# A change to a kernel

A Trainium2 kernel in raw Bass for eight cores. Each change is traced through the code before it is run; then its result is given, and at the end why.

## The inputs

From the reference program:

~~~python
kernel_name = 'mk_macaron_d1_jaxref_1024_d0da2c'
~~~

The reference program's inputs, by name, type and shape, before any split over the cores:

~~~text
L0_attn_hidden_states: float32 [8, 4096, 1024]
L0_attn_w_q: float32 [1024, 1024]
L0_attn_w_k: float32 [1024, 1024]
L0_attn_w_v: float32 [1024, 1024]
L0_attn_w_o: float32 [1024, 1024]
L0_attn_gate: float32 [1]
L0_attn_memory: float32 [1024, 1024]
L0_attn_memory_norm: float32 [1024]
L0_ffn_cn_w1: float32 [1024, 1024]
L0_ffn_cn_b1: float32 [1024]
L0_ffn_cn_w2: float32 [1024, 512]
L0_ffn_cn_b2: float32 [512]
L0_ffn_cn_w3: float32 [512, 256]
L0_ffn_cn_b3: float32 [256]
L0_ffn_cn_w4: float32 [256, 1]
L0_ffn_cn_b4: float32 [1]
L0_ffn_gc_w1: float32 [1024, 512]
L0_ffn_gc_b1: float32 [512]
L0_ffn_gc_w2: float32 [512, 256]
L0_ffn_gc_b2: float32 [256]
L0_ffn_gc_w3: float32 [256, 1]
L0_ffn_gc_b3: float32 [1]
L0_ffn_adaptive_range: float32 [1]
~~~

## The kernel

This version passes the check below. Parts that the changes do not touch are left out, as marked.

~~~python
import numpy as np
from contextlib import ExitStack
import concourse.bass as bass
import concourse.mybir as mybir
from concourse.bass_utils import run_bass_kernel_spmd
F32 = mybir.dt.float32
BF16 = mybir.dt.bfloat16
AF = mybir.ActivationFunctionType
ALU = mybir.AluOpType
AX = mybir.AxisListType
D = 1024
SEQ = 4096
DT = 8
T = 512
NB = SEQ // T
NTT = 4
LN_EPS = 1e-5
EPS = 1e-6
P_B1, P_B2, P_B3, P_GB1, P_GB2, P_MN, P_W4, P_GW3 = 0, 8, 12, 14, 18, 20, 28, 30
# ... lines 20 to 25 left out
FILL_FIRST = [(0, 0, 0), (2, 2, 5), (2, 3, 0)]
FOLD_ONLY = [(1, 1, 3), (1, 1, 3), (3, 3, 0)]
FOLD_MORE = [(3, 2, 0), (3, 2, 0), (3, 3, 0)]
VALUES = [(1, 1, 1), (1, 1, 1), (1, 1, 0)]
# ... lines 30 to 35 stand in the diff
P_SUMS = {4 * b + 7: b for b in range(2, NB - 1)}
P_LAST = 10
QK_ORDER = ["qk"] + ["kq"] * (NB - 1)
def qk_index(which, b, et):
# ... lines 40 to 42 left out
def part(table, k, place, first=0):
    first += sum(sum(f) for f in table[:k]) + sum(table[k][:place])
# ... lines 45 to 65 left out
    def up(self, key, by=1):
        self.n += by
        self.counts[key] = self.n
        return self.sem, by
    def at(self, key):
        if self.final:
            return self.sem, self.counts[key]
        return self.sem, self.counts.get(key, 1)
    def now(self):
        return self.sem, self.n
class Banks:
# ... lines 77 to 80 left out
    def take(self, key):
        self.slots[key] = (self.n % 8, self.n // 8)
        self.n += 1
        return self.slots[key]
    def at(self, key):
        if self.final:
            return self.slots[key]
        return self.slots.get(key, (0, 0))
# ... lines 89 to 92 left out
def emit(plan, final):
# ... lines 94 to 96 left out
    def din(name, shape):
        return nc.dram_tensor(name, shape, F32, kind="ExternalInput").ap()
# ... lines 99 to 115 left out
    x1_d = nc.dram_tensor("x1_d", [SEQ, D], F32, kind="Internal").ap()
    x2_d = nc.dram_tensor("x2_d", [SEQ, D], F32, kind="Internal").ap()
    top = [1152]
    def sb(name, shape, dt, off=None):
        n = int(np.prod(shape[1:])) * (4 if dt == F32 else 2)
        if off is None:
            off = top[0]
            top[0] += -(-n // 32) * 32
        return nc.alloc_sbuf_tensor_at(name, shape, dt, offset=off), off
    w1, _ = sb("w1", [128, DT, D], BF16)
    w2, _ = sb("w2", [128, DT, 512], BF16)
    w3, _ = sb("w3", [128, 4, 256], BF16)
    w4r, _ = sb("w4r", [128, 2, 128], BF16)
    gw3r, _ = sb("gw3r", [128, 2, 128], BF16)
    wq_sb, xa = sb("wq_sb", [128, DT, D], BF16)
    wk_sb, _ = sb("wk_sb", [128, DT, D], BF16)
    wvo, _ = sb("wvo", [128, DT, D], BF16)
    wmo, xa3 = sb("wmo", [128, DT, D], BF16)
    x0_ring, _ = sb("x0_ring", [128, 8, D], F32, xa + 16384)
    wv_st, _ = sb("wv_st", [128, DT, D], BF16, xa)
    wo_st, _ = sb("wo_st", [128, DT, D], BF16, xa + 16384)
    mem_st, _ = sb("mem_st", [128, DT, D], BF16, xa)
    gw1a, _ = sb("gw1a", [128, DT, 512], BF16, xa)
    gw2a, _ = sb("gw2a", [128, 4, 256], BF16, xa + 8192)
    u_x, _ = sb("u_x", [128, DT, T], BF16, xa3)
    v_x, _ = sb("v_x", [128, DT, T], BF16, xa3 + 8192)
    gw1c, _ = sb("gw1c", [128, DT, 512], BF16, xa + 16384)
    gw2c, _ = sb("gw2c", [128, 4, 256], BF16, xa + 16384 + 8192)
    s_f, sf = sb("s_f", [128, DT, D], F32)
    s_bf, sbf = sb("s_bf", [128, DT, D], BF16)
    u_a, _ = sb("u_a", [128, 2, DT, T], BF16, sf)
    v_a, _ = sb("v_a", [128, 2, DT, T], BF16, sf + 16384)
    u_c, _ = sb("u_c", [128, 2, DT, T], BF16, sf)
    v_c, _ = sb("v_c", [128, 2, DT, T], BF16, sf + 16384)
    p1_a, _ = sb("p1_a", [128, DT, T], BF16, sbf)
    h1_a, _ = sb("h1_a", [128, DT, T], BF16, sbf + 8192)
    p1_c, _ = sb("p1_c", [128, DT, T], BF16, sbf)
    h1_c, _ = sb("h1_c", [128, DT, T], BF16, sbf + 8192)
    xt, _ = sb("xt", [128, 2, DT, T], BF16)
    xr, xro = sb("xr", [128, 4, D], F32)
    xtok, _ = sb("xtok", [128, NTT, D], BF16)
    xtok_b, _ = sb("xtok_b", [128, NTT, D], BF16, xro)
    r0 = top[0]
    top[0] += 40960
    ffn = {}
    for ph in "AC":
        ffn[ph] = dict(
            w1n=sb("w1n_" + ph, [128, 4, D], BF16, r0 if ph == "A" else xa)[0],
            h2=sb("h2_" + ph, [128, 4, T], BF16, r0 + 16384)[0],
            h3=sb("h3_" + ph, [128, 2, T], BF16, r0 + 20480)[0],
            ctr=sb("ctr_" + ph, [128, 12, 32], F32, r0 + 22528)[0],
            kt=sb("kt_" + ph, [128, 2, T], F32, r0 + 32768 if ph == "A" else xa + 8192)[0],
            xs=sb("xs_" + ph, [128, 4, T], BF16, r0 + 36864 if ph == "A" else xa + 12288)[0],
            cbf=sb("cbf_" + ph, [128, T], BF16, r0 + 30720)[0],
            th=sb("th_" + ph, [128, 3, T], F32, r0 + 24576)[0])
    tq_a, _ = sb("tq_a", [128, 2, D], F32, r0 + 8192)
    tq_7, _ = sb("tq_7", [128, NTT, D], F32, sf)
# ... lines 173 to 178 stand in the diff
    sq, _ = sb("sq", [128, DT, T], BF16, r0 + 24576)
    a_t, _ = sb("a_t", [128, 1280], BF16, r0 + 32768)
    ebuf, _ = sb("ebuf", [128, 2, T], BF16, r0 + 36864)
    zmn, _ = sb("zmn", [128, DT, 2], BF16, r0 + 38912)
    A_OFF = [0, 512, 896, 1152]
    idb, _ = sb("idb", [128, 128], BF16)
    mask, _ = sb("mask", [128, T], BF16)
    onesz, _ = sb("onesz", [128, 128], BF16)
    pack, _ = sb("pack", [128, P_N], F32)
    ones32, _ = sb("ones32", [128, 128], F32, r0 + 24576)
    iota_a, _ = sb("iota_a", [128, 128], F32, r0 + 28672)
    iota_b, _ = sb("iota_b", [128, 128], F32, r0 + 29696)
    half, _ = sb("half", [128, 2], F32)
    misc, _ = sb("misc", [128, 16], F32)
    b4h, gb3h, kap, ar7 = (misc[:, i:i + 1] for i in range(4))
    tg, omg, gact, mnp = (misc[:, i:i + 1] for i in range(4, 8))
    c0 = {"A": misc[:, 8:9], "C": misc[:, 9:10]}
    gtan = {"A": misc[:, 10:11], "C": misc[:, 11:12]}
    gsig, actv = misc[:, 12:13], misc[:, 13:14]
    bnq, _ = sb("bnq", [128, 2, NTT, 4, 6], F32)
    mv, _ = sb("mv", [128, 2, NTT, 2], F32)
    st_r, _ = sb("st_r", [128, 32], F32)
    st_nm, _ = sb("st_nm", [128, 32], F32)
    st_nmr, _ = sb("st_nmr", [128, 32], F32)
    st_hr, _ = sb("st_hr", [128, 32], F32)
    st_ir, _ = sb("st_ir", [128, 32], F32, r0 + 24064)
    st_q, _ = sb("st_q", [128, 32], F32, r0 + 24192)
    st_mup, _ = sb("st_mup", [128, 32], F32, r0 + 24320)
    tmp, _ = sb("tmp", [128, 12, 4], F32)
    qsum, _ = sb("qsum", [128, NTT, 4], F32)
    ck, _ = sb("ck", [128, 3, NTT], F32, r0 + 24448)
    tk, _ = sb("tk", [128, 2, 8, NTT], F32)
    rlm, _ = sb("rlm", [128, 2, 2, NTT], F32, r0 + 35840)
    macc, _ = sb("macc", [128, DT, NB], F32)
    msum, _ = sb("msum", [128, DT], F32, r0 + 31744)
    m_bf, _ = sb("m_bf", [128, DT], BF16, r0 + 31776)
    h1g, _ = sb("h1g", [128, 4], BF16, r0 + 31808)
    h2g, _ = sb("h2g", [128, 2], BF16, r0 + 31840)
    zacc, _ = sb("zacc", [128, DT], F32, r0 + 35904)
    zf, _ = sb("zf", [128, DT], F32, r0 + 35936)
    assert top[0] <= 229344, top[0]
    ps = nc.alloc_psum_tensor("ps", [128, 8, 512], F32)
    def sem(name):
        return st.enter_context(nc.semaphore(name))
    def sig(name):
        return Signal(sem(name), plan.setdefault(name, {}), final)
    bank_full = [sem(f"bank_full{i}") for i in range(8)]
    bank_free = [sem(f"bank_free{i}") for i in range(8)]
    banks = Banks(plan.setdefault("banks", {}), final)
# ... lines 228 to 233 stand in the diff
    xn2_st = [sig(f"xn2_st{i}") for i in range(4)]
    xn3_st = [sig(f"xn3_st{i}") for i in range(4)]
    sk_st = sig("sk_st")
# ... lines 237 to 254 left out
    mul_ok = sig("mul_ok")
    pre_ok = sig("pre_ok")
    turn_ok = sig("turn_ok")
    h1_ok = sig("h1_ok")
    ctr_ok = sig("ctr_ok")
    tok_ok = sig("tok_ok")
    norm_ok = sig("norm_ok")
    x_ok = sig("x_ok")
    xs_ok = sig("xs_ok")
    tq_ok = sig("tq_ok")
    zinit_ok = sig("zinit_ok")
    msum_ok = sig("msum_ok")
    c0_ok = sig("c0_ok")
    e_ok = sig("e_ok")
# ... lines 269 to 274 stand in the diff
        return tq_7[:, tt, :] if b == NB - 1 else tq_a[:, tt % 2, :]
    def uv_buffers(ph, b):
        return ffn[ph]["u"][SLOT[ph][b]], ffn[ph]["v"][SLOT[ph][b]]
    def xtok_tile(ph, b, tt):
        return (xtok_b if ph == "P" and b % 2 == 1 else xtok)[:, tt, :]
    def xt_item(ph, b):
# ... lines 281 to 286 stand in the diff
        bk, use = banks.at(key)
        return bank_full[bk], use + 1
    def freed_at(key):
        bk, use = banks.at(key)
        return bank_free[bk], use + 1
    def tensor_program(te):
        def take(key):
            bk, use = banks.take(key)
            if use:
                te.wait_ge(bank_free[bk], use)
            return bk
        def transposes(ph, b):
            for bk2 in range(4):
# ... lines 300 to 309 left out
                i.then_inc(bank_full[bk], 1)
# ... lines 311 to 334 left out
        def layer2(ph, b, k):
            bks = [take(("L2", ph, b, k, et)) for et in range(4)]
# ... lines 337 to 347 left out
        def layer3(ph, b, k):
            bks = [take(("L3", ph, b, k, et)) for et in range(2)]
# ... lines 350 to 387 left out
        def fold_group(which, g):
            src = wv_st if which == "v" else mem_st
# ... lines 390 to 455 left out
        def memory_out(b, tt, eh):
# ... lines 457 to 466 left out
            i.then_inc(bank_full[bk], 1)
        def local_out(b, tt, eh):
# ... lines 469 to 482 left out
            i.then_inc(bank_full[bk], 1)
        def state_group(b, g):
# ... lines 485 to 492 left out
            i.then_inc(bank_full[bk], 1)
        def filler(ph, b, k, place):
            for kind, which, g in fillers(ph, b, k, place):
                if kind == "UV":
                    uv_group(ph, which, g)
                elif kind == "F":
# ... lines 499 to 501 left out
        def cycle(ph, b, k):
            layer2(ph, b, k)
            filler(ph, b, k, 0)
            layer3(ph, b, k)
# ... lines 506 to 511 stand in the diff
                  start=True, stop=True).then_inc(bank_full[bk], 1)
        transposes("P", 0)
        token_sums("P", 0)
# ... lines 515 to 563 left out
                    state_group(b, g)
        for g in range(NG):
            uv_group("C", 0, g)
            if g == 11:
# ... lines 568 to 576 stand in the diff
            if ph == "A" and b > 0:
                s.wait_ge(*xn2_st[tt].at(b - 1))
            elif ph == "A":
                s.wait_ge(*xn1_st[tt].at(4 * (NB - 2) + tt))
                s.wait_ge(*full_at(("M", "P", NB - 2)))
            elif ph == "B":
                s.wait_ge(*(xn3_st[tt].at(b - 1) if b > 0 else xn2_st[tt].at(NB - 1)))
                if b > 0 and tt == 0:
                    s.wait_ge(*full_at(("M", "B", b - 1)))
            elif b >= 2:
                s.wait_ge(*full_at(("M", "P", b - 2)))
                if b >= 4:
                    s.wait_ge(*xn1_st[i % 8].at(i - 8))
            if ph == "P":
                s.wait_ge(*x0_ld[i % 8].at(i))
                s.wait_ge(*stat_ok.at(i // 2))
                src, scale, bias = x0_ring[:, i % 8, :], st_r[:, i:i + 1], st_nmr[:, i:i + 1]
            elif ph == "A":
                s.wait_ge(*norm_ok.at(b))
                s.wait_ge(*x_ok.at((ph, i)))
                src, scale, bias = (xr[:, tt, :], tk[:, b % 2, 5, tt:tt + 1],
                                    tk[:, b % 2, 6, tt:tt + 1])
            else:
                s.wait_ge(*nrm_ok.at((b, tt)))
                src, scale, bias = xr[:, tt, :], st_r[:, i:i + 1], st_nmr[:, i:i + 1]
            s.activation(out=xtok_tile(ph, b, tt), in_=src, func=AF.Identity, scale=scale,
                         bias=bias).then_inc(*xn_ok.up((ph, b, tt)))
        def transposed(b):
            for bk2 in range(2):
                bk, use = banks.at(("T", "P", b, bk2))
                s.wait_ge(bank_full[bk], use + 1)
                s.activation(out=pair(xt[:, b], bk2),
                             in_=ps[:, bk, :].bitcast(BF16).rearrange("p (a t) -> p a t", a=2),
                             func=AF.Copy).then_inc(bank_free[bk], 1)
# ... lines 611 to 622 left out
        def spread(ph, b, tt):
            x, t, sc = xr[:, tt, :], spread_buffer(ph, b, tt), tk[:, b % 2]
            s.wait_ge(*tok_ok.at((ph, b)))
            s.wait_ge(*xr_ld[tt].at(xr_item(ph, 4 * b + tt)))
            if ph == "A" and b < NB - 1:
                if 4 * b + tt >= 2:
                    s.wait_ge(*x_ok.at((ph, 4 * b + tt - 2)))
            elif ph == "C" and b > 0:
                s.wait_ge(*x_ok.at((ph, 4 * b + tt - 4)))
            for q, src, m, a in ((0, 2, 1, 3), (1, 3, 2, 4), (2, 0, 2, 4), (3, 1, 1, 3)):
                i = s.activation(out=t[:, q * 256:(q + 1) * 256],
                                 in_=x[:, src * 256:(src + 1) * 256], func=AF.Identity,
                                 scale=sc[:, m, tt:tt + 1], bias=sc[:, a, tt:tt + 1])
            i.then_inc(*tq_ok.up((ph, b, tt)))
        def gelu1(ph, b, k, p):
            if k == 0:
                s.wait_ge(*freed_at(("UV", ph, b, 3 * (2 * p + 1) + 1)))
                src = pair(uv_buffers(ph, b)[0], p)
            else:
                s.wait_ge(*pre_ok.at((ph, b, k, p)))
                src = pair(ffn[ph]["p1"], p)
# ... lines 644 to 647 left out
        def gelu2(ph, b, k):
            for et in range(4):
                bk, use = banks.at(("L2", ph, b, k, et))
                s.wait_ge(bank_full[bk], use + 1)
                s.activation(out=ffn[ph]["h2"][:, et, :], in_=ps[:, bk, :], func=AF.Gelu,
                             bias=pack[:, P_B2 + et:P_B2 + et + 1]).then_inc(bank_free[bk], 1)
        def gelu3(ph, b, k):
            for et in range(2):
                bk, use = banks.at(("L3", ph, b, k, et))
                s.wait_ge(bank_full[bk], use + 1)
                s.activation(out=ffn[ph]["h3"][:, et, :], in_=ps[:, bk, :], func=AF.Gelu,
                             bias=pack[:, P_B3 + et:P_B3 + et + 1]).then_inc(bank_free[bk], 1)
        def tanh4(ph, b, k):
# ... lines 661 to 664 left out
            s.activation(out=ffn[ph]["th"][:, k, :], in_=ps[:, bk, :], func=AF.Tanh, scale=0.5,
                         bias=b4h).then_inc(bank_free[bk], 1)
        def gnet(ph, layer):
            bk, use = banks.at(("G", ph, layer))
            s.wait_ge(bank_full[bk], use + 1)
            if layer == 1:
                for et in range(4):
                    i = s.activation(out=h1g[:, et:et + 1], in_=ps[:, bk, et:et + 1], func=AF.Gelu,
                                     bias=pack[:, P_GB1 + et:P_GB1 + et + 1])
            elif layer == 2:
                for et in range(2):
                    i = s.activation(out=h2g[:, et:et + 1], in_=ps[:, bk, et:et + 1], func=AF.Gelu,
                                     bias=pack[:, P_GB2 + et:P_GB2 + et + 1])
            else:
                i = s.activation(out=gtan[ph], in_=ps[:, bk, 0:1], func=AF.Tanh, scale=0.5,
                                 bias=gb3h)
            i.then_inc(bank_free[bk], 1)
        def fold_group(which, g):
# ... lines 683 to 685 left out
            s.wait_ge(bank_full[bk], use + 1)
            dst = wvo if which == "v" else wmo
            s.activation(out=dst[:, g // 2, 0:T], in_=ps[:, bk, :],
                         func=AF.Copy).then_inc(bank_free[bk], 1)
        def value_group(b, g):
            bk, use = banks.at(("VO", b, g))
            s.wait_ge(bank_full[bk], use + 1)
            s.activation(out=v_sb[:, g // 2, (g % 2) * T:(g % 2 + 1) * T], in_=ps[:, bk, :],
                         func=AF.Copy).then_inc(bank_free[bk], 1)
# ... lines 695 to 702 left out
        def cycle(ph, b, k):
# ... lines 704 to 725 left out
            if b > 0 and k < 2:
                spread(ph, b - 1, 2 * k)
            if b > 0 and k == 2:
# ... lines 729 to 734 stand in the diff
            if n >= 2:
                s.wait_ge(*freed_at(qk_key(n - 2)))
            s.wait_ge(bank_full[bk], use + 1)
            s.activation(out=ebuf[:, n % 2, :], in_=ps[:, bk, :],
                         func=AF.Exp).then_inc(*e_ok.up(n))
        def state_group(b, g):
            dt, eh = g // 2, g % 2
            s.wait_ge(*freed_at(("S", b, g)))
            if b > 0 and g == 0:
                s.wait_ge(*full_at(("PL", b, NTT - 1, 1)))
# ... lines 745 to 747 left out
        s.wait_ge(*const_ld.at("pack"))
        s.activation(out=tg, in_=pack[:, P_GATE:P_GATE + 1], func=AF.Tanh,
                     scale=0.5).then_inc(*gate_ok.up("gate"))
        for tt in range(NTT):
# ... lines 752 to 769 left out
        for tt in range(1, NTT):
# ... lines 771 to 782 left out
        for b in range(NB):
# ... lines 784 to 801 left out
            for tt in range(3):
                normalize("B", b, tt)
        k_group("C", 0, 0)
        k_group("C", 0, 3)
        normalize("B", NB - 1, 3)
        nc.scalar.preload_act_table_set("gelu_and_others")
        for g in range(6, NG):
            k_group("C", 0, g)
            if g in (13, 16, 19):
# ... lines 811 to 821 stand in the diff
            v.wait_ge(*dve_seq.now())
        def statistics(ph, b, tt):
            if tt == 0 and b >= 2:
                v.wait_ge(*stat2_ok.at((ph, b - 2)))
            elif tt == 0 and ph == "B":
                v.wait_ge(*stat2_ok.at(("P", NB - 2 + b)))
            if ph == "P":
                v.wait_ge(*x0_ld[(4 * b + tt) % 8].at(4 * b + tt))
                src = x0_ring[:, (4 * b + tt) % 8, :]
            else:
                v.wait_ge(*freed_at(("PL", b, tt, 1)))
                src = xr[:, tt, :]
# ... lines 834 to 838 left out
        def transposed(b):
            for bk2 in range(2, 4):
                bk, use = banks.at(("T", "P", b, bk2))
                v.wait_ge(bank_full[bk], use + 1)
                v.tensor_copy(out=pair(xt[:, b], bk2),
                              in_=ps[:, bk, :].bitcast(BF16).rearrange("p (a t) -> p a t", a=2)
                              ).then_inc(bank_free[bk], 1)
        def uv_group(ph, b, g):
# ... lines 847 to 849 left out
            u, vv = uv_buffers(ph, b)
            bk, use = banks.at(("UV", ph, b, g))
            v.wait_ge(*freed_at(("UV", ph, b, 3 * et)))
            v.wait_ge(bank_full[bk], use + 1)
            if which == 1:
                v.scalar_tensor_tensor(out=u[:, et, :], in0=ps[:, bk, :],
                                       scalar=pack[:, P_B1 + et:P_B1 + et + 1],
                                       in1=ffn[ph]["kt"][:, et % 2, :], op0=ALU.add,
                                       op1=ALU.add).then_inc(bank_free[bk], 1)
            else:
                v.tensor_tensor(out=vv[:, et, :], in0=ffn[ph]["kt"][:, et % 2, :],
                                in1=ps[:, bk, :], op=ALU.subtract).then_inc(bank_free[bk], 1)
# ... lines 862 to 907 left out
        def token_couplings(ph, b):
            v.wait_ge(*freed_at(("L4", ph, b, 2)))
            if b > 0:
                v.wait_ge(*tok_ok.at((ph, b - 1)))
            rows = ffn[ph]["th"][:, :, :].rearrange("p k t -> p (k t)")
            for q in range(4):
                i = v.transpose(out=ffn[ph]["ctr"][32 * q:32 * q + 32, :, :],
                                in_=rows[32 * q:32 * q + 32, :].rearrange(
                                    "p (a t) -> p a t", t=128)[:, :, 32 * q:32 * q + 32])
            i.then_inc(*ctr_ok.up((ph, b)))
        def coupled(ph, b, k):
            u, vv = uv_buffers(ph, b)
            p1 = ffn[ph]["p1"]
            c = ffn[ph]["cbf"][:, :].unsqueeze(1).broadcast_to([128, 2, T])
            v.wait_ge(*freed_at(("L4", ph, b, k - 1)))
            step(v.tensor_scalar(out=ffn[ph]["cbf"][:, :], in0=ffn[ph]["th"][:, k - 1, :],
                                 scalar1=kap, scalar2=c0[ph], op0=ALU.mult, op1=ALU.add))
            term = p1 if k == 1 else u
            if k == 1:
                v.wait_ge(*freed_at(("UV", ph, b, NG - 1)))
            for p in range(5):
                if p < 4:
                    i = v.tensor_tensor(out=pair(term, p), in0=pair(vv, p), in1=c, op=ALU.mult)
                    i.then_inc(*mul_ok.up((ph, b, k, p)))
                if p > 0:
                    v.wait_ge(*mul_ok.at((ph, b, k, p - 1)))
                    i = v.tensor_tensor(out=pair(p1, p - 1), in0=pair(p1, p - 1),
                                        in1=pair(u, p - 1), op=ALU.add)
                    i.then_inc(*pre_ok.up((ph, b, k, p - 1)))
# ... lines 937 to 940 left out
        def turn(ph, b):
            u, vv = uv_buffers(ph, b)
            c = ffn[ph]["cbf"][:, :].unsqueeze(1).broadcast_to([128, 2, T])
            for p in range(5):
                if p < 4:
                    i = v.tensor_tensor(out=pair(u, p), in0=pair(u, p), in1=c, op=ALU.mult)
                    i.then_inc(*turn_ok.up((ph, b, p)))
                if p > 0:
                    v.wait_ge(*turn_ok.at((ph, b, p - 1)))
                    i = v.tensor_tensor(out=pair(vv, p - 1), in0=pair(vv, p - 1),
                                        in1=pair(u, p - 1), op=ALU.subtract)
# ... lines 952 to 958 stand in the diff
        def fold_group(which, g):
            if g % 2 == 0:
                return
            bk, use = banks.at(("F", which, g))
            v.wait_ge(bank_full[bk], use + 1)
            dst = wvo if which == "v" else wmo
            v.tensor_copy(out=dst[:, g // 2, T:D], in_=ps[:, bk, :]).then_inc(bank_free[bk], 1)
# ... lines 966 to 971 left out
        def cycle(ph, b, k):
# ... lines 973 to 976 left out
            if k > 0:
                coupled(ph, b, k)
                filler(ph, b, k - 1, 2)
                if b > 0:
                    combine(ph, b - 1, k - 1)
                if k == 1:
                    turn(ph, b)
                elif b > 0:
                    combine(ph, b - 1, 2)
            filler(ph, b, k, 0)
# ... lines 987 to 992 stand in the diff
            v.wait_ge(*e_ok.at(n))
            step(v.tensor_scalar(out=ebuf[:, n % 2, :], in0=ebuf[:, n % 2, :], scalar1=1.0,
                                 scalar2=None, op0=ALU.min))
            if which == "q":
                v.scalar_tensor_tensor(out=sq[:, et, :], in0=ps[:, bk, :], scalar=1.0,
                                       in1=ebuf[:, n % 2, :], op0=ALU.add,
                                       op1=ALU.max).then_inc(bank_free[bk], 1)
            else:
                if et == 0:
                    v.wait_ge(*(sk_st.at(b - 1) if b else norm_ok.at(NB - 1)))
                v.scalar_tensor_tensor(out=sk[:, et, :], in0=ps[:, bk, :], scalar=1.0,
                                       in1=ebuf[:, n % 2, :], op0=ALU.add, op1=ALU.max,
                                       accum_out=zacc[:, et:et + 1]).then_inc(bank_free[bk], 1)
        def state(b):
            for g in range(16):
# ... lines 1008 to 1010 left out
                v.wait_ge(bank_full[bk], use + 1)
# ... lines 1012 to 1016 left out
                i.then_inc(bank_free[bk], 1)
        def attention(b):
            if b == 0:
                step(v.memset(zmn[:, :, :], 0.0))
                v.tensor_copy(out=zmn[:, :, 1],
                              in_=pack[:, P_MN:P_MN + DT]).then_inc(*zmn_ok.up(0))
# ... lines 1023 to 1031 left out
            for jt in range(NTT):
                bk, use = banks.at(("A", b, jt))
                n = T - jt * 128
                v.wait_ge(bank_full[bk], use + 1)
# ... lines 1036 to 1098 left out
        bk, use = banks.at(("ACTIVE",))
        v.wait_ge(bank_full[bk], use + 1)
        v.tensor_scalar(out=actv, in0=ps[:, bk, 0:1], scalar1=EPS, scalar2=None,
                        op0=ALU.is_ge).then_inc(bank_free[bk], 1)
        v.wait_ge(bank_free[bk], use + 1)
        v.tensor_tensor(out=gact, in0=gsig, in1=actv, op=ALU.mult).then_inc(*misc_ok.up("misc"))
        v.wait_ge(*misc_ok.at("misc"))
        for tt in range(NTT):
# ... lines 1107 to 1135 left out
        token_couplings("A", NB - 1)
        combine("A", NB - 2, 3)
        for b in range(NB):
            attention(b)
        for g in range(NG):
            uv_group("C", 0, g)
            if g == 11:
                token_sums("B", NB - 1)
# ... lines 1144 to 1156 stand in the diff
            g.wait_ge(*pool_seq.now())
        def tt_(o, a, b, op):
            step(g.tensor_tensor(out=o, in0=a, in1=b, op=op))
        def ts_(o, a, s1, s2, op0, op1=None):
            if op1 is None:
                step(g.tensor_scalar(out=o, in0=a, scalar1=s1, scalar2=None, op0=op0))
            else:
                step(g.tensor_scalar(out=o, in0=a, scalar1=s1, scalar2=s2, op0=op0, op1=op1))
# ... lines 1165 to 1192 left out
        def tile_statistics(b, tt):
            n = 4 * b + tt
            mean, var = mv[:, b % 2, tt, 0:1], mv[:, b % 2, tt, 1:2]
            g.wait_ge(*bn_ok.at(("B", b, tt)))
# ... lines 1197 to 1205 left out
        def couplings(ph, b):
# ... lines 1207 to 1209 left out
            g.wait_ge(*ctr_ok.at((ph, b)))
            g.wait_ge(*c0_ok.at(ph))
            if b > 1:
                g.wait_ge(*x_ok.at((ph, 4 * (b - 2) + 3)))
# ... lines 1214 to 1217 left out
            c1, c2, c3 = (ck[:, i, :] for i in range(3))
# ... lines 1219 to 1232 left out
            g.tensor_tensor(out=o[4], in0=t[7], in1=t[8],
                            op=ALU.subtract).then_inc(*tok_ok.up((ph, b)))
            if ph == "A":
                g.wait_ge(*tok_ok.at((ph, b)))
# ... lines 1237 to 1240 left out
                tt_(t[4], t[1], t[1], ALU.mult)
                tt_(t[2], t[2], t[4], ALU.add)
                tt_(t[2], t[2], st_q[:, c], ALU.mult)
                tt_(t[4], t[1], st_mup[:, c], ALU.mult)
                tt_(t[6], t[4], t[4], ALU.mult)
                tt_(t[2], t[2], t[6], ALU.subtract)
                ts_(t[2], t[2], LN_EPS, None, ALU.add)
                tt_(o[5], t[2], half[:, 0:1].broadcast_to([128, 4]), ALU.pow)
# ... lines 1249 to 1254 stand in the diff
            g.wait_ge(*(freed_at(("PL", b, tt, 1)) if ph == "B" else x_ok.at((ph, i))))
            g.dma_start(out=dst[i * 128:(i + 1) * 128, :],
                        in_=xr[:, tt, :]).then_inc(*xr_st[tt].up(xr_item(ph, i), 16))
# ... lines 1258 to 1262 left out
        def load(dst, src, n, step, signal, key):
            for t in range(0, n, step):
                g.dma_start(out=dst[:, t:t + step, :],
                            in_=src[:, t:t + step, :]).then_inc(*signal.up(key, 16))
# ... lines 1267 to 1310 left out
        for tt in range(NTT):
            store_tile("A", NB - 1, tt)
        for tt in range(NTT):
            store_normalized("A", NB - 1, tt)
        for b in range(NB):
# ... lines 1316 to 1319 left out
            for tt in range(NTT):
                tile_statistics(b, tt)
                store_tile("B", b, tt)
# ... lines 1323 to 1334 stand in the diff
        def load_tiles(ph, b):
            src = {"A": hs, "B": x1_d, "C": x2_d}[ph]
            for tt in range(NTT):
                i = 4 * b + tt
                n = xr_item(ph, i)
                if n < 4:
                    q.wait_ge(*full_at(("M", "P", NB - 1)))
                    for k in range(4, 8):
                        q.wait_ge(*xn1_st[k].at(4 * (NB - 2) + k))
                if n >= 4:
                    q.wait_ge(*xr_st[tt].at(n - 4))
                    before = "ABC"[(n - 4) // 32], ((n - 4) % 32) // 4
                    if before[0] != "C":
# ... lines 1348 to 1353 stand in the diff
            if n < NB:
                q.wait_ge(*freed_at(("UV", "A", n, NG - 1)))
            elif n < 2 * NB:
# ... lines 1357 to 1359 left out
            for tt in range(NTT):
                if ph == "A":
                    q.wait_ge(*xn1_st[(4 * b + tt) % 8].at(4 * b + tt))
                else:
                    q.wait_ge(*(xn2_st if ph == "B" else xn3_st)[tt].at(b))
            q.dma_start(out=xt[:, b % 2], in_=src[b],
                        transpose=True).then_inc(*xt_ld[b % 2].up((ph, b), 16))
        def transpose_sk(b):
# ... lines 1368 to 1371 left out
            if b > 0:
                q.wait_ge(*full_at(("S", b - 1, 15)))
            else:
                q.wait_ge(*x_ok.at(("A", 4 * NB - 5)))
            q.dma_start(out=skt[:, :, :], in_=sk_d[b],
                        transpose=True).then_inc(*skt_ld.up(b, 16))
        q.dma_start(out=pack[:, :], in_=packed).then_inc(*const_ld.up("pack", 16))
# ... lines 1379 to 1403 left out
        for b in range(NB):
            if b == 0:
                transpose_sk(b)
            load_tiles("B", b)
            if 0 < b < NB - 1:
                transpose_sk(b)
            if b + 2 < NB:
                load_xt("B", b + 2)
            else:
                load_xt("C", b + 2 - NB)
        load_tiles("C", 0)
        load_xt("C", 2)
# ... lines 1416 to 1422 stand in the diff
        blk.vector(vector_program)
        blk.gpsimd(gpsimd_program)
        blk.sync(sync_program)
# ... lines 1426 to 1467 left out
~~~

## The check

Each version is built for the chip and then run in the instruction-level simulator with its race detector on. The run must end, and the outputs must be finite and agree with the reference within bounds. A version can fail by a data race, a semaphore race, a deadlock, NaN or inf, wrong values, a read of memory that it has not written, or a refusal by the build. The simulator fills memory that was never written with NaN and refuses most reads of bytes that still belong to an earlier tile.

## Change 1, to the kernel above

~~~diff
--- before.py
+++ after.py
@@ -30,6 +30,8 @@
 AHEAD = {"A": [2, 3, 4, None, 5, 6, 7, None], "C": [1, 2, 3, 4, 5, 6, 7, None]}
 SLOT = {"A": [0, 1, 2, 0, 1, 0, 1, 0], "C": [0, 1, 0, 1, 0, 1, 0, 1]}
 FOLD_V, FOLD_M = 3, 5
+LAST = NB - 1
+HT = T // 2
 P_UV = {**{4 + i: (0, i) for i in range(8)}, **{12 + i: (1, i) for i in range(5)},
         18: (1, 5), 19: (1, 6), 20: (1, 7), 24: (2, 0), 25: (2, 1)}
 P_L2, P_L3, P_L4 = 17, 19, 20
@@ -173,6 +175,9 @@
     tq_c, _ = sb("tq_c", [128, NTT, D], F32, xa + 32768)
     ffn["A"].update(u=[u_a[:, 0], u_a[:, 1], u_x], v=[v_a[:, 0], v_a[:, 1], v_x], p1=p1_a, h1=h1_a)
     ffn["C"].update(u=[u_c[:, 0], u_c[:, 1]], v=[v_c[:, 0], v_c[:, 1]], p1=p1_c, h1=h1_c)
+    xr_7, _ = sb("xr_7", [128, NTT, D], F32, xa3)
+    tq_7c, _ = sb("tq_7c", [128, NTT, D], F32, r0)
+    lin, _ = sb("lin", [128, 2, 5, NTT], F32, r0 + 24064)
     v_sb, _ = sb("v_sb", [128, NTT, D], BF16, r0)
     skt, _ = sb("skt", [128, NTT, D], BF16, r0 + 8192)
     sk, _ = sb("sk", [128, DT, T], BF16, r0 + 16384)
@@ -228,6 +233,7 @@
     const_ld = sig("const_ld")
     x0_ld = [sig(f"x0_ld{i}") for i in range(8)]
     xr_ld = [sig(f"xr_ld{i}") for i in range(4)]
+    xr_7_ld = [sig(f"xr_7_ld{i}") for i in range(4)]
     xr_st = [sig(f"xr_st{i}") for i in range(4)]
     xt_ld = [sig(f"xt_ld{i}") for i in range(2)]
     xn1_st = [sig(f"xn1_st{i}") for i in range(8)]
@@ -269,6 +275,10 @@
     rlm_ok = sig("rlm_ok")
     zmn_ok = sig("zmn_ok")
     sbf_ok = sig("sbf_ok")
+    lin_ok = sig("lin_ok")
+    tkl_ok = sig("tkl_ok")
+    tql_ok = sig("tql_ok")
+    tqp_ok = sig("tqp_ok")
     def spread_buffer(ph, b, tt):
         if ph == "C":
             return tq_c[:, tt, :]
@@ -281,6 +291,8 @@
         return "ABC".index(ph) * NB + b
     def xr_item(ph, tile):
         return "ABC".index(ph) * 32 + tile
+    def half_of(x, h):
+        return x[..., h * HT:(h + 1) * HT]
     def pair(x, p):
         return x[:, 2 * p:2 * p + 2, :]
     def full_at(key):
@@ -506,6 +518,52 @@
             filler(ph, b, k, 1)
             layer4(ph, b, k)
             filler(ph, b, k, 2)
+        def last_layer2(k, h, bks, kts):
+            for kt in kts:
+                if kt % 2 == 0:
+                    te.wait_ge(*h1_ok.at(("C", LAST, 0, kt // 2) if k == 0 else
+                                         ("C", LAST, k, kt // 2, h)))
+                for et in range(4):
+                    if kt == 0:
+                        bks.append(take(("L2", "C", LAST, k, et, h)))
+                    i = te.matmul(out=ps[:, bks[et], 0:HT], lhsT=w2[:, kt, et * 128:(et + 1) * 128],
+                                  rhs=half_of(ffn["C"]["h1"][:, kt, :], h), start=(kt == 0),
+                                  stop=(kt == DT - 1))
+                    if kt == DT - 1:
+                        i.then_inc(bank_full[bks[et]], 1)
+        def last_layer3(k, h):
+            bks = [take(("L3", "C", LAST, k, et, h)) for et in range(2)]
+            for kt in range(4):
+                te.wait_ge(*freed_at(("L2", "C", LAST, k, kt, h)))
+                for et in range(2):
+                    i = te.matmul(out=ps[:, bks[et], 0:HT], lhsT=w3[:, kt, et * 128:(et + 1) * 128],
+                                  rhs=half_of(ffn["C"]["h2"][:, kt, :], h), start=(kt == 0),
+                                  stop=(kt == 3))
+                    if kt == 3:
+                        i.then_inc(bank_full[bks[et]], 1)
+        def last_layer4(k, h):
+            bk = take(("L4", "C", LAST, k, h))
+            for kt in range(2):
+                te.wait_ge(*freed_at(("L3", "C", LAST, k, kt, h)))
+                i = te.matmul(out=ps[:, bk, 0:HT], lhsT=w4r[:, kt, :],
+                              rhs=half_of(ffn["C"]["h3"][:, kt, :], h),
+                              start=(kt == 0), stop=(kt == 1))
+            i.then_inc(bank_full[bk], 1)
+        def last_cycles():
+            behind = None
+            for k in range(3):
+                for h in range(2):
+                    bks = []
+                    last_layer2(k, h, bks, range(0, 3))
+                    if behind is not None:
+                        last_layer3(*behind)
+                    last_layer2(k, h, bks, range(3, 6))
+                    if behind is not None:
+                        last_layer4(*behind)
+                    last_layer2(k, h, bks, range(6, 8))
+                    behind = k, h
+            last_layer3(*behind)
+            last_layer4(*behind)
         bk = take(("ACTIVE",))
         te.wait_ge(*misc_ok.at("mn"))
         te.matmul(out=ps[:, bk, 0:1], lhsT=ones32[:, :], rhs=mnp,
@@ -568,9 +626,10 @@
                 token_sums("B", NB - 1)
             if g in (13, 16, 19):
                 gnet("C", (13, 16, 19).index(g) + 1)
-        for b in range(NB):
+        for b in range(LAST):
             for k in range(3):
                 cycle("C", b, k)
+        last_cycles()
     def scalar_program(s):
         def normalize(ph, b, tt):
             i = 4 * b + tt
@@ -729,6 +788,60 @@
                 spread(ph, b - 1, 3)
                 if ph == "A":
                     normalize("A", b - 1, 2)
+        def last_gelu1(k, h, p):
+            s.wait_ge(*pre_ok.at(("C", LAST, k, p, h)))
+            s.activation(out=half_of(pair(ffn["C"]["h1"], p), h),
+                         in_=half_of(pair(ffn["C"]["p1"], p), h),
+                         func=AF.Gelu).then_inc(*h1_ok.up(("C", LAST, k, p, h)))
+        def last_gelu2(k, h, et):
+            bk, use = banks.at(("L2", "C", LAST, k, et, h))
+            s.wait_ge(bank_full[bk], use + 1)
+            s.activation(out=half_of(ffn["C"]["h2"][:, et, :], h), in_=ps[:, bk, 0:HT], func=AF.Gelu,
+                         bias=pack[:, P_B2 + et:P_B2 + et + 1]).then_inc(bank_free[bk], 1)
+        def last_gelu3(k, h):
+            for et in range(2):
+                bk, use = banks.at(("L3", "C", LAST, k, et, h))
+                s.wait_ge(bank_full[bk], use + 1)
+                s.activation(out=half_of(ffn["C"]["h3"][:, et, :], h), in_=ps[:, bk, 0:HT],
+                             func=AF.Gelu,
+                             bias=pack[:, P_B3 + et:P_B3 + et + 1]).then_inc(bank_free[bk], 1)
+        def last_tanh(k, h):
+            if k == 0 and h == 0:
+                s.wait_ge(*ctr_ok.at(("C", LAST - 1)))
+            bk, use = banks.at(("L4", "C", LAST, k, h))
+            s.wait_ge(bank_full[bk], use + 1)
+            s.activation(out=half_of(ffn["C"]["th"][:, k, :], h), in_=ps[:, bk, 0:HT], func=AF.Tanh,
+                         scale=0.5, bias=b4h).then_inc(bank_free[bk], 1)
+        def last_cycles():
+            for k in range(3):
+                for h in range(2):
+                    nxt = (k, 1) if h == 0 else (k + 1, 0)
+                    first = nxt[0] == 0 or nxt[0] == 3
+                    last_gelu2(k, h, 0)
+                    last_gelu2(k, h, 1)
+                    if not first:
+                        last_gelu1(*nxt, 0)
+                    last_gelu2(k, h, 2)
+                    if not first:
+                        last_gelu1(*nxt, 1)
+                    last_gelu2(k, h, 3)
+                    if not first:
+                        last_gelu1(*nxt, 2)
+                        last_gelu1(*nxt, 3)
+                    last_gelu3(k, h)
+                    last_tanh(k, h)
+                    if (k, h) == (0, 1):
+                        spread("C", LAST - 1, 0)
+                    elif (k, h) == (1, 1):
+                        spread("C", LAST - 1, 1)
+            s.wait_ge(*tkl_ok.at(1))
+            s.wait_ge(*xr_7_ld[2].at("ld"))
+            sc = tk[:, LAST % 2]
+            for q, src, m, a in ((0, 2, 1, 3), (1, 3, 2, 4), (2, 0, 2, 4), (3, 1, 1, 3)):
+                i = s.activation(out=tq_7c[:, 2, q * 256:(q + 1) * 256],
+                                 in_=xr_7[:, 2, src * 256:(src + 1) * 256], func=AF.Identity,
+                                 scale=sc[:, m, 2:3], bias=sc[:, a, 2:3])
+            i.then_inc(*tql_ok.up(2))
         def elu(b, which, et):
             n = qk_index(which, b, et)
             bk, use = banks.at(("QK", which, b, et))
@@ -811,11 +924,10 @@
                 gnet("C", (13, 16, 19).index(g) + 1)
         for p in range(4):
             gelu1("C", 0, 0, p)
-        for b in range(NB):
+        for b in range(LAST):
             for k in range(3):
                 cycle("C", b, k)
-        for tt in range(NTT):
-            spread("C", NB - 1, tt)
+        last_cycles()
     def vector_program(v):
         def step(i):
             i.then_inc(*dve_seq.up(dve_seq.n))
@@ -952,7 +1064,10 @@
             step(i)
         def combine(ph, b, tt):
             x = xr[:, tt, :]
-            v.wait_ge(*tq_ok.at((ph, b, tt)))
+            if (ph, b) == ("C", LAST - 1) and tt > 1:
+                v.wait_ge(*tqp_ok.at(tt))
+            else:
+                v.wait_ge(*tq_ok.at((ph, b, tt)))
             v.scalar_tensor_tensor(out=x, in0=x, scalar=tk[:, b % 2, 0, tt:tt + 1],
                                    in1=spread_buffer(ph, b, tt), op0=ALU.mult,
                                    op1=ALU.add).then_inc(*x_ok.up((ph, 4 * b + tt)))
@@ -987,6 +1102,102 @@
             filler(ph, b, k, 1)
             if k == 2 and b + 1 < NB and AHEAD[ph][b + 1] is not None:
                 feature_sums(ph, AHEAD[ph][b + 1])
+        def last_coupled(k, h):
+            u, vv = uv_buffers("C", LAST)
+            p1 = ffn["C"]["p1"]
+            c = half_of(ffn["C"]["cbf"], h)
+            cb = c.unsqueeze(1).broadcast_to([128, 2, HT])
+            v.wait_ge(*freed_at(("L4", "C", LAST, k - 1, h)))
+            step(v.tensor_scalar(out=c, in0=half_of(ffn["C"]["th"][:, k - 1, :], h),
+                                 scalar1=kap, scalar2=c0["C"], op0=ALU.mult, op1=ALU.add))
+            term = p1 if k == 1 else u
+            for p in range(5):
+                if p < 4:
+                    i = v.tensor_tensor(out=half_of(pair(term, p), h), in0=half_of(pair(vv, p), h),
+                                        in1=cb, op=ALU.mult)
+                    i.then_inc(*mul_ok.up(("C", LAST, k, p, h)))
+                if p > 0:
+                    v.wait_ge(*mul_ok.at(("C", LAST, k, p - 1, h)))
+                    i = v.tensor_tensor(out=half_of(pair(p1, p - 1), h),
+                                        in0=half_of(pair(p1, p - 1), h),
+                                        in1=half_of(pair(u, p - 1), h), op=ALU.add)
+                    i.then_inc(*pre_ok.up(("C", LAST, k, p - 1, h)))
+        def last_turn(h):
+            u, vv = uv_buffers("C", LAST)
+            c = half_of(ffn["C"]["cbf"], h).unsqueeze(1).broadcast_to([128, 2, HT])
+            for p in range(5):
+                if p < 4:
+                    i = v.tensor_tensor(out=half_of(pair(u, p), h), in0=half_of(pair(u, p), h), in1=c,
+                                        op=ALU.mult)
+                    i.then_inc(*turn_ok.up(("C", LAST, p, h)))
+                if p > 0:
+                    v.wait_ge(*turn_ok.at(("C", LAST, p - 1, h)))
+                    i = v.tensor_tensor(out=half_of(pair(vv, p - 1), h),
+                                        in0=half_of(pair(vv, p - 1), h),
+                                        in1=half_of(pair(u, p - 1), h), op=ALU.subtract)
+            step(i)
+        def last_columns(k, h):
+            v.wait_ge(*freed_at(("L4", "C", LAST, k, h)))
+            if k == 0 and h == 0:
+                v.wait_ge(*tok_ok.at(("C", LAST - 1)))
+            row = half_of(ffn["C"]["th"][:, k, :], h)
+            n = 4 * k + 2 * h
+            for q in range(4):
+                i = v.transpose(out=ffn["C"]["ctr"][32 * q:32 * q + 32, n:n + 2, :],
+                                in_=row[32 * q:32 * q + 32, :].rearrange(
+                                    "p (a t) -> p a t", t=128)[:, :, 32 * q:32 * q + 32])
+            i.then_inc(*ctr_ok.up(("C", LAST, k, h)))
+        def last_scalars(h):
+            n = 8 + 2 * h
+            o = tk[:, LAST % 2, 0:5, 2 * h:2 * h + 2]
+            th = ffn["C"]["ctr"][:, n:n + 2, 0].unsqueeze(1).broadcast_to([128, 5, 2])
+            v.wait_ge(*ctr_ok.at(("C", LAST, 2, h)))
+            v.wait_ge(*lin_ok.at(h))
+            v.wait_ge(*x_ok.at(("C", 4 * LAST - 5)))
+            step(v.tensor_tensor(out=o, in0=lin[:, 1, :, 2 * h:2 * h + 2], in1=th, op=ALU.mult))
+            v.tensor_tensor(out=o, in0=o, in1=lin[:, 0, :, 2 * h:2 * h + 2],
+                            op=ALU.add).then_inc(*tkl_ok.up(h))
+        def last_spread(tt):
+            v.wait_ge(*tkl_ok.at(tt // 2))
+            v.wait_ge(*xr_7_ld[tt].at("ld"))
+            sc = tk[:, LAST % 2]
+            for q, src, m, a in ((0, 2, 1, 3), (1, 3, 2, 4), (2, 0, 2, 4), (3, 1, 1, 3)):
+                i = v.tensor_scalar(out=tq_7c[:, tt, q * 256:(q + 1) * 256],
+                                    in0=xr_7[:, tt, src * 256:(src + 1) * 256],
+                                    scalar1=sc[:, m, tt:tt + 1], scalar2=sc[:, a, tt:tt + 1],
+                                    op0=ALU.mult, op1=ALU.add)
+            i.then_inc(*tql_ok.up(tt))
+        def last_combine(tt):
+            x = xr_7[:, tt, :]
+            v.wait_ge(*tql_ok.at(tt))
+            v.scalar_tensor_tensor(out=x, in0=x, scalar=tk[:, LAST % 2, 0, tt:tt + 1],
+                                   in1=tq_7c[:, tt, :], op0=ALU.mult,
+                                   op1=ALU.add).then_inc(*x_ok.up(("C", 4 * LAST + tt)))
+        def last_cycles():
+            token_couplings("C", LAST - 1)
+            combine("C", LAST - 2, 3)
+            for h in range(2):
+                last_coupled(1, h)
+                last_turn(h)
+                last_columns(0, h)
+            last_coupled(2, 0)
+            last_columns(1, 0)
+            combine("C", LAST - 1, 0)
+            last_coupled(2, 1)
+            last_columns(1, 1)
+            combine("C", LAST - 1, 2)
+            combine("C", LAST - 1, 3)
+            last_columns(2, 0)
+            last_scalars(0)
+            combine("C", LAST - 1, 1)
+            for tt in range(2):
+                last_spread(tt)
+                last_combine(tt)
+            last_columns(2, 1)
+            last_scalars(1)
+            last_spread(3)
+            last_combine(3)
+            last_combine(2)
         def elu(b, which, et):
             n = qk_index(which, b, et)
             bk, use = banks.at(("QK", which, b, et))
@@ -1144,13 +1355,10 @@
                 mean_of_tokens("C")
         feature_sums("C", 1)
         coupling_offset("C")
-        for b in range(NB):
+        for b in range(LAST):
             for k in range(3):
                 cycle("C", b, k)
-        token_couplings("C", NB - 1)
-        combine("C", NB - 2, 3)
-        for tt in range(NTT):
-            combine("C", NB - 1, tt)
+        last_cycles()
     def gpsimd_program(g):
         def step(i):
             i.then_inc(*pool_seq.up(pool_seq.n))
@@ -1249,6 +1457,53 @@
                 tt_(t[4], st_nm[:, c], t[4], ALU.subtract)
                 g.tensor_tensor(out=o[6], in0=t[4], in1=o[5],
                                 op=ALU.mult).then_inc(*norm_ok.up(b))
+        def pool_spread(b, tt):
+            x, t, sc = xr[:, tt, :], spread_buffer("C", b, tt), tk[:, b % 2]
+            g.wait_ge(*tok_ok.at(("C", b)))
+            g.wait_ge(*xr_ld[tt].at(xr_item("C", 4 * b + tt)))
+            g.wait_ge(*x_ok.at(("C", 4 * b + tt - 4)))
+            for q, src, m, a in ((0, 2, 1, 3), (1, 3, 2, 4), (2, 0, 2, 4), (3, 1, 1, 3)):
+                i = g.tensor_scalar(out=t[:, q * 256:(q + 1) * 256],
+                                    in0=x[:, src * 256:(src + 1) * 256],
+                                    scalar1=sc[:, m, tt:tt + 1], scalar2=sc[:, a, tt:tt + 1],
+                                    op0=ALU.mult, op1=ALU.add)
+            i.then_inc(*tqp_ok.up(tt))
+        def last_couplings(h):
+            c, hr, nm = slice(2 * h, 2 * h + 2), st_hr, st_nm
+            n = slice(4 * LAST + 2 * h, 4 * LAST + 2 * h + 2)
+            base, slope = [lin[:, 0, i, c] for i in range(5)], [lin[:, 1, i, c] for i in range(5)]
+            t = [tmp[:, i, 0:2] for i in range(8)]
+            g.wait_ge(*ctr_ok.at(("C", LAST, 1, h)))
+            for k in range(2):
+                ts_(ck[:, k, c], ffn["C"]["ctr"][:, 4 * k + 2 * h:4 * k + 2 * h + 2, 0], kap, c0["C"],
+                    ALU.mult, ALU.add)
+            c1, c2 = ck[:, 0, c], ck[:, 1, c]
+            tt_(t[0], c1, c2, ALU.mult)
+            ts_(t[0], t[0], -1.0, 1.0, ALU.mult, ALU.add)
+            tt_(t[1], c1, c2, ALU.add)
+            tt_(slope[1], t[0], hr[:, n], ALU.mult)
+            tt_(base[1], t[1], hr[:, n], ALU.mult)
+            ts_(base[0], slope[1], 1.0, None, ALU.add)
+            ts_(slope[0], base[1], -1.0, None, ALU.mult)
+            ts_(base[2], base[1], -1.0, None, ALU.mult)
+            ts_(slope[2], slope[1], -1.0, None, ALU.mult)
+            tt_(t[2], slope[1], base[1], ALU.add)
+            tt_(t[3], slope[1], base[1], ALU.subtract)
+            tt_(base[3], t[2], nm[:, n], ALU.mult)
+            tt_(base[4], t[3], nm[:, n], ALU.mult)
+            tt_(slope[3], t[3], nm[:, n], ALU.mult)
+            ts_(slope[4], base[3], -1.0, None, ALU.mult)
+            for i in range(5):
+                ts_(t[4], slope[i], c0["C"], None, ALU.mult)
+                tt_(base[i], base[i], t[4], ALU.add)
+            i = g.tensor_scalar(out=lin[:, 1, :, c], in0=lin[:, 1, :, c], scalar1=kap, scalar2=None,
+                                op0=ALU.mult)
+            i.then_inc(*lin_ok.up(h))
+        def store_last(tt):
+            i = 4 * LAST + tt
+            g.wait_ge(*x_ok.at(("C", i)))
+            g.dma_start(out=out[i * 128:(i + 1) * 128, :],
+                        in_=xr_7[:, tt, :]).then_inc(*xr_st[tt].up(xr_item("C", i), 16))
         def store_tile(ph, b, tt):
             dst = {"A": x1_d, "B": x2_d, "C": out}[ph]
             i = 4 * b + tt
@@ -1323,12 +1578,22 @@
                 if tt > 0:
                     store_normalized("B", b, tt - 1)
             store_normalized("B", b, NTT - 1)
-        for b in range(NB):
+        for b in range(LAST):
             couplings("C", b)
             if b > 0:
                 store_tile("C", b - 1, 3)
-            for tt in range(3 if b < NB - 1 else NTT):
-                store_tile("C", b, tt)
+            if b < LAST - 1:
+                for tt in range(3):
+                    store_tile("C", b, tt)
+        pool_spread(LAST - 1, 2)
+        pool_spread(LAST - 1, 3)
+        last_couplings(0)
+        store_tile("C", LAST - 1, 0)
+        last_couplings(1)
+        for tt in (2, 3, 1):
+            store_tile("C", LAST - 1, tt)
+        for tt in (0, 1, 3, 2):
+            store_last(tt)
         for tt in range(NTT):
             g.wait_ge(*xr_st[tt].at(xr_item("C", 4 * (NB - 1) + tt)))
     def sync_program(q):
@@ -1348,6 +1613,13 @@
                         q.wait_ge(*xn_ok.at((before[0], before[1], tt)))
                 q.dma_start(out=xr[:, tt, :],
                             in_=src[i * 128:(i + 1) * 128, :]).then_inc(*xr_ld[tt].up(n, 16))
+        def load_last():
+            q.wait_ge(*full_at(("PL", LAST, NTT - 1, 1)))
+            for tt in range(NTT):
+                i = 4 * LAST + tt
+                q.wait_ge(*xr_st[tt].at(xr_item("B", i)))
+                q.dma_start(out=xr_7[:, tt, :],
+                            in_=x2_d[i * 128:(i + 1) * 128, :]).then_inc(*xr_7_ld[tt].up("ld", 16))
         def load_xt(ph, b):
             src = {"A": xn1_d, "B": xn2_d, "C": xn3_d}[ph]
             n = xt_item(ph, b) - 2
@@ -1416,7 +1688,9 @@
         for b in range(1, NB):
             if b + 2 < NB:
                 load_xt("C", b + 2)
-            load_tiles("C", b)
+            if b < LAST:
+                load_tiles("C", b)
+        load_last()
     with nc.Block() as blk:
         blk.tensor(tensor_program)
         blk.scalar(scalar_program)
~~~

### Trace

**Step 1. The diff, hunk by hunk.**
- Constants: `LAST = NB - 1` = 7, `HT = T // 2` = 256.
- Buffers: `xr_7` at `xa3`, `tq_7c` at `r0`, `lin` at `r0 + 24064`.
- Signals: `xr_7_ld[0..3]`, `lin_ok`, `tkl_ok`, `tql_ok`, `tqp_ok`.
- Helper: `half_of`.
- Tensor: layers 2 to 4 of block 7 are split into halves and staggered in `last_cycles`.
- Scalar: half-width gelu and tanh, spreads of block 6 tiles 0 and 1, and the spread of block 7 tile 2 into `tq_7c`, signalled on `tql_ok`.
- Vector: `combine` waits on `tqp_ok` for block 6 tiles 2 and 3; half-width coupling, turn, columns, scalars, spreads and combines.
- Pool: `pool_spread`, `last_couplings`, `store_last`.
- Sync: `load_last` replaces `load_tiles("C", 7)`.

**Step 2. Space.** `xr_7` takes 4*1024*4 = 16384 bytes, which is the size of `wmo` at `xa3`. `tq_c` spans `xa + 32768` to `xa + 49152`, which is `xa3`, so it touches but does not overlap. `tq_7c` covers `r0` to `r0 + 16384`, the bytes of `v_sb` and `skt`; `h2_C` starts at `r0 + 16384`. `lin` takes 160 bytes, to `r0 + 24224`. `ctr` ends at `r0 + 24064`, and `ck` starts at `r0 + 24448`. It aliases `st_ir` and `st_q`, whose bytes `sk` already covers in phase B. `top[0]` does not grow.

**Step 3. Is `wmo` still read when `load_last` writes `xr_7`?** `q.wait_ge(*full_at(("PL", LAST, NTT - 1, 1)))` waits for the last such matmul group of phase B. The Trainium skill's TensorE page says matmuls complete in program order, so earlier readers are finished. The body of `memory_out` is left out.

**Step 4. PSUM bank rotation.** Number the takes from L2(0,0) = 0..3. L2(0,1) is 4..7, L3(0,0) is 8, 9 and L4(0,0) is 10. L2(1,0) is 11..14 and needs the frees of 3..6. The last of these, 6, is `last_gelu2(0, 1, 2)`, which scalar issues after `last_gelu1(1, 0, 0)`. Tensor has waited for that same gelu1 at kt 0, so nothing circles. L3(0,1) is 15, 16 and needs 7 and 8; L4(0,1) is 17 and needs 9. L2(1,1) is 18..21 and needs 10..13, and the same order serves. The final L3 and L4 need only earlier evacuations. The rotation does not stall.

**Step 5. Does the dropped wait on `("UV", ph, b, NG - 1)` leave vector reading `vv` too early?** `last_coupled(1, 0)` waits for L4(0,0) to be freed. Before that matmul tensor made at least eight takes after UV group 23 (L2(0,0) four, L2(0,1) four), and L3(0,0) then follows. One of these takes re-uses group 23's bank and waits for its `bank_free`. The vector write of `vv` is therefore ordered through tensor and scalar.

**Step 6. `h1`, `p1`, `th`, `ctr` halves.** `last_gelu1(1, 0, p)` overwrites half 0 after L2(0,1) is full, hence after L2(0,0) has read. `last_tanh(0, 0)` waits on `ctr_ok.at(("C", 6))`, so `th` was transposed. `last_columns(0, 0)` waits on `tok_ok.at(("C", 6))`, so pool has read the old `ctr`. Column index `n = 4 * k + 2 * h` reaches 0..11.

**Step 7. Pool arithmetic.** With A = (1-c1c2) - c3(c1+c2) and B = (c1+c2) + c3(1-c1c2), the lists give 1+hr·A, hr·B, -hr·B and biases nm·hr(A+B), nm·hr(A-B). Adding `slope*c0` before scaling the slope by `kap` gives base + slope·c3. Each step is followed by its wait. The values agree with the printed spread pattern.

**Step 8. Stores.** `store_tile("C", 6, tt)` and `store_last(tt)` may both be in flight on `xr_st[tt]`. The later wait is only for the total, which needs both full counts. The B values waited on in `load_last` were passed already when sync loaded earlier C blocks.

**Step 9. The new signals, one incrementer at a time.** `tkl_ok` is raised by vector only: h=0 gives 1, h=1 gives 2. `lin_ok` and `tqp_ok` are raised by pool only. `tql_ok` has two incrementers: scalar has `i.then_inc(*tql_ok.up(2))`, and vector's `last_spread` has `i.then_inc(*tql_ok.up(tt))` for tt = 0, 1, 3. Does the count assigned to each key match the run order?

`up` does `self.n += by` and `self.counts[key] = self.n`, so counts follow the order in which the programs are emitted. The printed tail has `blk.vector(vector_program)` then gpsimd and sync, and the diff context places `blk.tensor(tensor_program)` and `blk.scalar(scalar_program)` before it. Scalar is emitted ahead of vector. Counting from zero, as a fresh semaphore does:
- key 2 (scalar): 1
- key 0 (vector): 2
- key 1: 3
- key 3: 4

**Step 10. Run it.** Vector reaches `last_scalars(0)`, which raises `tkl_ok` to 1. After `combine("C", 6, 1)`, `last_spread(0)` waits for `tkl_ok` ≥ 1 and passes, then raises `tql_ok` to 1. `last_combine(0)` does `v.wait_ge(*tql_ok.at(tt))`, which is ≥ 2. The missing increment can come only from scalar's tile 2, as vector's next one is in `last_spread(1)`, behind this wait.

Scalar, before its tile 2 spread, does `s.wait_ge(*tkl_ok.at(1))`, which is ≥ 2. That second increment is in `last_scalars(1)`, which vector issues after `last_combine(0)` and `last_combine(1)`. Vector waits for scalar, and scalar waits for vector. No timing breaks the circle.

**Step 11. Could another emission order rescue it?** If vector were emitted first, keys 0, 1, 3 would get 1, 2, 3 and key 2 would get 4. Then the wait ≥ 3 for tile 3 could be met by scalar's increment, a semaphore race. The printed order is scalar first, so this case does not apply.

**Step 12. Operand rules.** Pool's new operands are all in SBUF. Vector's half-width writes to PSUM do not exist; its outputs are SBUF. `x[..., a:b]` on a tensor handle depends on the builder's indexing, which no printed line shows.

**Step 13. Weighing.** The halves, banks and aliases close. The shared `tql_ok` gives a certain circular wait near the end of block 7, on every schedule, before any output of that block is stored. The forecast is a deadlock between vector at `last_combine(0)` and scalar at its tile 2 spread, with pool then waiting on `x_ok` for block 7.

Verdict before the run: it deadlocks (chance of passing: 4 in 100).

### Result

The version deadlocked.

~~~text
DeadlockException: Deadlock detected!
simulate(): machine quiescent with 5 timeline(s) still parked — deadlock:
  Core 0: ACT waits for DVE, DVE waits for ACT.
  Core 0: ACT is stuck at I-13525 (EventSemaphore, just before kernel.py:841): tkl_ok (Sem193) is 1 and must be >= 2. DVE I-17303 (TensorTensor, kernel.py:1158) would add 1, but comes 20 instructions after I-17283, where DVE is stuck.
  Core 0: DVE is stuck at I-17283 (EventSemaphore, just before kernel.py:1173): tql_ok (Sem194) is 1 and must be >= 2. ACT I-13530 (Activation, kernel.py:841) would add 1, but comes 5 instructions after I-13525, where ACT is stuck; 2 more instructions would add to it.
  Core 0: SP is stuck at I-19708 (EventSemaphore, just after kernel.py:1621): barrier_Pool_Activation_PE_DVE_SP_release (Sem97) is 0 and must be >= 1. PL I-19711 (EventSemaphore) would add 4, but comes 15 instructions after I-19136, where PL is stuck.
  Core 0: PL is stuck at I-19136 (EventSemaphore, just before kernel.py:1505): x_ok (Sem182) is 60 and must be >= 61. DVE I-17284 (TensorScalarPtr, kernel.py:1173) would add 1, but comes 1 instruction after I-17283, where DVE is stuck; 3 more instructions would add to it.
  Core 0: PE is stuck at I-19704 (EventSemaphore, just after kernel.py:548): barrier_Pool_Activation_PE_DVE_SP_release (Sem97) is 0 and must be >= 1. PL I-19711 (EventSemaphore) would add 4, but comes 15 instructions after I-19136, where PL is stuck.
~~~

## Trying a fix

Steps 9 and 10 found this: DVE at kernel.py:1173 needs `tql_ok` ≥ 2, ACT at 841 needs `tkl_ok` ≥ 2, each from the other. Tile 2 needs a count apart from vector's; `tq_ok`, raised by scalar alone in `spread`, supplies one without another semaphore.

~~~diff
--- before.py
+++ after.py
@@ -842,5 +842,5 @@
                                  in_=xr_7[:, 2, src * 256:(src + 1) * 256], func=AF.Identity,
                                  scale=sc[:, m, 2:3], bias=sc[:, a, 2:3])
-            i.then_inc(*tql_ok.up(2))
+            i.then_inc(*tq_ok.up(("C", LAST, 2)))
         def elu(b, which, et):
             n = qk_index(which, b, et)
@@ -1170,5 +1170,5 @@
         def last_combine(tt):
             x = xr_7[:, tt, :]
-            v.wait_ge(*tql_ok.at(tt))
+            v.wait_ge(*(tq_ok.at(("C", LAST, 2)) if tt == 2 else tql_ok.at(tt)))
             v.scalar_tensor_tensor(out=x, in0=x, scalar=tk[:, LAST % 2, 0, tt:tt + 1],
                                    in1=tq_7c[:, tt, :], op0=ALU.mult,
~~~

With vector alone raising `tql_ok`, tiles 0, 1 and 3 get counts 1, 2 and 3 in its own order, so `last_scalars(1)` is reached and scalar is released. The tile 2 increment of `tq_ok` follows vector's wait for block 6 tile 1, by way of `tkl_ok`, so no earlier wait counts it. The remaining risk is a race or wrong value at the end of block 7, which the deadlock hid. Chance of passing: 88 in 100.

The patched version passed the check.

The simulator reported no deadlock, no race and no value out of bounds in this run; the patched version was not run on a chip. The patch cures the fault: `tql_ok` and `tq_ok` each have one engine raising them, in planned order. It adds no wait and keeps the split of the spreads between scalar and vector. A counter of its own for tile 2, declared beside `tql_ok`, should serve as well, at the price of one semaphore.

## Why change 1 failed

The deciding rule is in the code: `up` does `self.n += by` and stores the total under the key, so a wait at a key asks for as many increments as were emitted up to and including that key. Scalar's increment for tile 2 is emitted first and so is counted in vector's wait for tile 0, yet it can run only after vector has passed that wait. The order among the increments that a wait counts does not matter to it, as long as all of them can come before it and none that it does not count can stand in for one of them. Before the change, scalar alone raised `tq_ok` for these spreads, in its own program order. The waits themselves are circular, so a chip would hang too (not run).

The trace in hindsight. The forecast was right. Steps 9 and 10 decided it, and they hold. Step 3 left `memory_out`'s body open, and step 12 the slice form `x[..., a:b]`; the patched version's pass found no fault at either in the simulator. Step 11's semaphore race concerns an emission order that the code does not have (not run).

To carry over. When work signalled by one engine is split over two that share a counter whose wait values are planned in emission order, number the increments in that order and, for each wait, compare the increments that it counts with those that can have run by then. Check for a wait that needs an increment placed behind it through the other engine.
